# A change to a kernel

A Trainium2 kernel in raw Bass. Each change is traced through the code before it is run; then its result is given, and at the end why.

## The inputs

From the reference program:

~~~python
kernel_name = 'mk_conv_attn_hybrid_d4_conv_nhwc128_r2_65a61b'
~~~

The reference program's inputs, by name, type and shape:

~~~text
x: float32 [2, 32, 32, 64]
L0_conv_w_in: float32 [256, 64]
L0_conv_conv_w: float32 [128, 1, 3, 3]
L0_conv_conv_b: float32 [128]
L0_conv_x_proj_w: float32 [4, 40, 128]
L0_conv_dt_w: float32 [4, 128, 8]
L0_conv_dt_b: float32 [4, 128]
L0_conv_A_logs: float32 [512, 16]
L0_conv_Ds: float32 [512]
L0_conv_ln_w: float32 [128]
L0_conv_ln_b: float32 [128]
L0_conv_w_out: float32 [64, 128]
L1_conv_Wf: float32 [64, 64]
L1_conv_bf: float32 [64]
L1_conv_Wi: float32 [64, 64]
L1_conv_bi: float32 [64]
L1_conv_Wd: float32 [64, 64]
L1_conv_bd: float32 [64]
L1_conv_A_real: float32 [32, 7, 7]
L1_conv_A_imag: float32 [32, 7, 7]
L1_conv_B_real: float32 [32, 7, 7]
L1_conv_B_imag: float32 [32, 7, 7]
L2_attn_w_in: float32 [384, 64]
L2_attn_w_out: float32 [64, 128]
L2_attn_b_out: float32 [64]
L2_attn_ln_w: float32 [64]
L2_ffn_router_w: float32 [64, 8]
L2_ffn_router_b: float32 [8]
L2_ffn_expert_w: float32 [8, 64, 64]
L2_ffn_expert_b: float32 [8, 64]
L3_attn_v_matrix: float32 [4, 8, 1, 64, 64]
L3_attn_q_matrix: float32 [4, 8, 1, 64, 64]
L3_ffn_sigma: float32 [16]
L3_ffn_phi: float32 [2048, 16]
L3_ffn_M_u: float32 [4, 3, 64, 64]
L3_ffn_M_phi_plus: float32 [4, 16, 64, 64]
L3_ffn_M_phi_minus: float32 [4, 16, 64, 64]
L3_ffn_log_weights: float32 [4]
L3_ffn_gumbel: float32 [4]
~~~

## The kernel

This version passes the check below. Parts that the changes do not touch are left out, as marked.

~~~python
from contextlib import ExitStack
import numpy as np
import concourse.bass as bass
from concourse import mybir
F32 = mybir.dt.float32
F32R = mybir.dt.float32r
ALU = mybir.AluOpType
ACT = mybir.ActivationFunctionType
AX = mybir.AxisListType
ADD, SUB, MUL, MAX, MIN = ALU.add, ALU.subtract, ALU.mult, ALU.max, ALU.min
P = 128
B, H, W, C = 2, 32, 32, 64
L = H * W
HALF = L // 2
DI, NS, RANK = 128, 16, 8
DIRS = (1, 2, 3, 0)
ND = len(DIRS)
GROUPS = DI // (P // NS)
UNITS = ND * B * GROUPS
PER = B * GROUPS
C2 = C // 2
KK = 49
T2 = 16
HEADS, DH = 4, 32
QKV = 3 * HEADS * DH
TILES = 8
UN = TILES * B
E = 8
LAYERS, LH = 4, 8
KF = 16
TAPS = 3
TOE = 2 * HALF + 1
SPANS = ((0, 64), (64, 128), (128, 256), (256, 512))
LOG_RATE_MAX, STEP_MIN = 69.0, 1e-28
_o = 0
CONST = {}
# ... lines 37 to 40 left out
NCONST = _o
V_CONVB, V_D, V_LNW, V_LNB, V_BF, V_BI, V_BD, NVEC = 0, 1, 5, 6, 7, 9, 11, 13
R_BOUT, R_LNW, R_RB, R_LW, R_GU, NROW = 0, 64, 128, 136, 140, 144
STEPS = {
# ... lines 45 to 52 left out
def wait(engine, sem, value):
    if isinstance(value, int) and value <= 0:
        return
    engine.wait_ge(sem, value)
def program(nc, x_cm, consts, vec, rows, sel_c, w_in, conv_w, w_dt, w_bc, par, w_out, w_gate, ab, dft,
            w_qv, w_k, w_attn, w_router, w_expert, b_expert, v_t, q_t, phi, sigma, m_phi, m_u, out):
    with ExitStack() as ctx:
        def sb(name, shape, dtype=F32):
            return ctx.enter_context(nc.sbuf_tensor(name, shape, dtype))
        sems = {}
        def sig(name):
            if name not in sems:
                sems[name] = ctx.enter_context(nc.semaphore(name))
            return sems[name]
        steps_made = {engine: 0 for engine in STEPS}
        def step_of(name):
            return next((engine, names.index(name) + 1) for engine, names in STEPS.items() if name in names)
        def reach(name):
            engine, value = step_of(name)
            steps_made[engine] += 1
            assert steps_made[engine] == value, name
            return sig(engine + "_steps")
        def after(name):
            engine, value = step_of(name)
            return sig(engine + "_steps"), value
        ps = ctx.enter_context(nc.psum_tensor("ps", [P, 8, HALF], F32))
        def banks(a, n=2):
            return ps[:, a:a + n, :].rearrange("p a n -> p (a n)")
        cst = sb("cst", [P, NCONST])
        vecs = sb("vecs", [P, NVEC])
        rowb = sb("rowb", [P, NROW])
# ... lines 84 to 86 left out
        tok = sb("tok", [P, TILES, P])
        def con(name):
            return cst[:, CONST[name][0]:CONST[name][1]]
        ident = con("ident")
        sel = sb("sel", [P, 8, P], F32R)
# ... lines 92 to 95 left out
        AREA = 36 * L + KF
        area = sb("area", [P, AREA])
        cut = [0]
        def take(n):
            a = cut[0]
            cut[0] += n
            assert cut[0] <= AREA, cut
            return area[:, a:a + n]
# ... lines 104 to 106 left out
        decay = take(2 * L).rearrange("p (s n) -> p s n", s=2)
        drive = take(4 * L).rearrange("p (s n) -> p s n", s=4)
        state = take(8 * L).rearrange("p (s n) -> p s n", s=8)
        tz, ta, te, tw = take(L), take(L), take(L), take(L)
        ysum = (tz, ta)
        tu = tok[:].rearrange("p j n -> p (j n)")
        high = lambda t: t.bitcast(F32R)
        spec = take(2 * L).rearrange("p (r n) -> p r n", r=4)
        ai2, bi2 = (take(L).rearrange("p (r n) -> p r n", r=2) for _ in range(2))
        w_all = take(ND * 3 * P).rearrange("p (k a m) -> p k a m", k=ND, a=3)
        w_now = take(3 * P).rearrange("p (a m) -> p a m", a=3)
        x_norm = state[:, 0, :]
        response = drive[:, 0, :], drive[:, 1, :]
        sel_in = drive[:, 2, :]
        w_dt_sb = drive[0:RANK, 3, :].rearrange("p (a k m) -> p a k m", a=2, k=ND)
        w_front = state[:, 2:4, :].rearrange("p s n -> p (s n)")[:, 0:11 * DI]
        w_taps, w_in_sb = w_front[:, 0:9 * DI], w_front[:, 9 * DI:]
        convw_b = state[:, 4:6, :].rearrange("p s n -> p (s n)")[:, 0:9 * DI]
        ab_sb = state[0:2 * KK, 4:6, :].rearrange("p s n -> p (s n)")[:, 9 * DI:9 * DI + P].rearrange(
            "p (f m) -> p f m", f=2)
        dft_sb = state[:, 6:8, :]
        cut[0] = 0
        xn1, sp_f, sp_i, sp_r, sp_a, sp_x, sp_d, sp_o, sp_v, sp_m, sp_n, sp_s = (take(L) for _ in range(12))
        cut[0] = 0
        toep = take(KF * TOE).rearrange("p (k n) -> p k n", k=KF)
# ... lines 132 to 137 left out
        cut[0] = KF * TOE
# ... lines 139 to 141 left out
        cut[0] = tail
# ... lines 143 to 149 left out
        cut[0] = tail
# ... lines 151 to 155 left out
        cut[0] = KF * TOE + 4 * L
# ... lines 157 to 161 left out
        cut[0] = later
# ... lines 163 to 166 left out
        cut[0] = tail
# ... lines 168 to 175 left out
        small = sb("small", [P, 352])
# ... lines 177 to 183 left out
        phi_dram = nc.dram_tensor("phi_scaled", [2 * KF, 640], F32)
        def chainer(engine, sem):
            count = [0]
            def link(ins, hold=True):
                count[0] += 1
                ins.then_inc(sem, 1)
                if hold:
                    engine.wait_ge(sem, count[0])
            return link
        HEAD = 8
        def scan_loop(engine, slot):
            for s in range(HEAD):
                slot(0, s)
            with engine.Fori(0, ND - 1) as k:
                for s in range(HEAD, PER):
                    slot(k, s)
                for s in range(HEAD):
                    slot(k + 1, s)
            for s in range(HEAD, PER):
                slot(ND - 1, s)
        def split_slot(k, s):
            b, i = divmod(s, GROUPS)
            return B * k + b, b, i
        def following(k, b):
            return (k, 1) if b == 0 else (k + 1, 0)
        def ends(k, b):
            return isinstance(k, int) and k == ND - 1 and b == B - 1
        POOL_COLS = 160
        def recurrence(engine, link, cols):
            def pairs(t):
                return t.rearrange("p (r n) -> p r n", r=2)[:, :, cols]
            width = cols.stop - cols.start
            f, i, r, x, d, o, v, m, n = (pairs(t) for t in (sp_f, sp_i, sp_r, sp_x, sp_d, sp_o, sp_v, sp_m, sp_n))
            s, lg = pairs(sp_s), pairs(sp_a)
            def both(t):
                return t.unsqueeze(1).broadcast_to([P, 2, width])
            def tt(out, a, b, op, hold=True):
                link(engine.tensor_tensor(out, a, b, op), hold)
            engine.wait_ge(sig("gates_out"), 3)
            tt(m, both(spec[:, 2, cols]), x, MUL, False)
            tt(n, bi2[:, :, cols], x[:, ::-1, :], MUL, False)
            tt(v, r, lg, ADD)
            tt(m, m, n, ADD, False)
            engine.wait_ge(sig("gates_out"), 5)
            tt(v, v, i, MUL, False)
            tt(d, both(spec[:, 0, cols]), f, MUL, False)
            tt(o, ai2[:, :, cols], f, MUL)
            tt(v, v, m, MUL)
            for level in range(4):
                tt(m, d, v, MUL, False)
                tt(n, o, v[:, ::-1, :], MUL)
                tt(m, m, n, ADD)
                tt(v, v, m, ADD, level == 3)
                if level < 3:
                    tt(s[:, 0, :], d[:, 0, :], d[:, 1, :], ADD, False)
                    tt(s[:, 1, :], o[:, 0, :], o[:, 1, :], MUL, False)
                    tt(n, d, d, MUL)
                    tt(o, o, both(s[:, 0, :]), MUL, False)
                    tt(d, n, both(s[:, 1, :]), ADD)
        def units(t):
            return t.rearrange("p (u c) -> p u c", u=UN)
        def over(t, n):
            return t.unsqueeze(2).broadcast_to([P, t.shape[1], n])
# ... lines 247 to 249 left out
        def norm_dve(dve, link, n, src, dst):
            for u in range(UN):
                ins = dve.bn_stats(bn[:, u, :], units(src)[:, u, :])
            link(ins)
            dve.tensor_tensor(st_sum, bn[:, :, 1], bn[:, :, 4], ADD)
            link(dve.tensor_tensor(st_dif, bn[:, :, 1], bn[:, :, 4], SUB), False)
            link(dve.tensor_tensor(st_var, bn[:, :, 2], bn[:, :, 5], ADD))
            link(dve.tensor_tensor(st_dif, st_dif, st_dif, MUL))
            dve.scalar_tensor_tensor(st_var, st_dif, C / 4, st_var, MUL, ADD).then_inc(sig("norm_var"), 1)
            link(dve.scalar_tensor_tensor(units(ln_c), over(st_sum, C), -0.5, units(src), MUL, ADD))
            dve.wait_ge(sig("norm_rstd"), n)
            dve.tensor_tensor(units(dst), units(ln_c), over(st_rstd, C), MUL).then_inc(sig("normed"), 1)
        def norm_act(act, link, n):
            act.wait_ge(sig("norm_var"), n)
            link(act.activation(st_rstd, st_var, ACT.Ln, bias=eps5[:], scale=1.0 / C))
            act.activation(st_rstd, st_rstd, ACT.Exp, scale=-0.5).then_inc(sig("norm_rstd"), 1)
        def filtered(engine, k, a, s):
            wait(engine, sig("convolved"), 2 * k + s + 1)
            if s == 0 and (not isinstance(k, int) or k >= 2):
                engine.wait_ge(sig("mixed"), k - 1)
            b = 0 if engine is nc.scalar else 1
            dst, src = filt[64 * s:64 * s + 64, a, b, :], banks(2 + 2 * s)[64 * b:64 * b + 64]
            if b == 0:
                engine.activation(dst, src, ACT.Copy).then_inc(sig("filtered_0"), 1)
            else:
                engine.tensor_copy(dst, src).then_inc(sig("filtered_1"), 1)
        def filter_loop(engine, split_rows):
            def pair_of(k0, more):
                for a in range(2):
                    for s in range(2):
                        filtered(engine, k0 + a, a, s)
                    if more:
                        split_rows(k0 + 2 + a, a)
            pair_of(0, True)
            with engine.Fori(1, KF // 2 - 1) as pair:
                pair_of(2 * pair, True)
            pair_of(KF - 2, False)
        def copy_g(engine, l, copy, src):
            b = 0 if engine is nc.vector else 1
            engine.wait_ge(sig("g_done"), l + 1)
            own = slice(64 * b, 64 * b + 64)
            extra = () if b == 0 else (ACT.Copy,)
            for row in range(2):
                at = slice(64 * row, 64 * row + 64)
                copy(g_two[at, b, at], src[own, own], *extra)
            copy(g_sb[own, own], src[own, own], *extra).then_inc(sig(f"g_ready_{b}"), 1)
        block = ctx.enter_context(nc.Block())
        @block.sync
        def _(sp):
            def load(name, dst, src):
                sp.dma_start(dst, src).then_inc(sig(name), 16)
            load("x_in", x_res[:], x_cm)
            load("w_in_in", w_in_sb, w_in)
# ... lines 303 to 319 left out
            def restack(n, b):
                for what, (ready, parts) in enumerate((("delta_split", (ta, te)), ("u_split", (tu, tw)))):
                    wait(sp, sig(ready), n + 1)
                    if what == 0:
                        wait(sp, sig("steps_spread"), GROUPS * (n - 1))
                    for part, src in enumerate(parts):
                        for half in range(2):
                            sp.dma_start(stack[64 * part:64 * part + 64, b, what, half, :].bitcast(F32),
                                         src[64 * half:64 * half + 64]).then_inc(sig("stacked"), 16)
# ... lines 329 to 355 left out
        def _(pool):
# ... lines 357 to 359 left out
            pool.memset(eps8[:], 1e-8)
            pool.memset(eps5[:], 1e-5).then_inc(sig("eps_set"), 1)
            pool.wait_ge(sig("w_in_in"), 16)
            pool.wait_ge(sig("conv_w_in"), 16)
            pool.tensor_tensor(w_taps.rearrange("p (t d) -> p t d", t=9), w_in_sb[:, 0:DI].unsqueeze(1).broadcast_to([P, 9, DI]),
                               convw_b.rearrange("p (t d) -> p t d", t=9), MUL).then_inc(sig("taps_ready"), 1)
            pool.memset(sig_sb[:, 1:2], 0.25).then_inc(sig("quarter"), 1)
            pool.wait_ge(sig("quarter"), 1)
            pool.wait_ge(sig("sigma_in"), 16)
            pool.wait_ge(sig("phi_in"), 16)
            link(pool.tensor_tensor(sig_sb[:, 2:3], sig_sb[:, 0:1], sig_sb[:, 1:2], ALU.pow))
            pool.tensor_scalar(phi_sb, phi_sb, sig_sb[:, 2:3], None, MUL).then_inc(sig("phi_scaled"), 1)
            def rest(n):
                wait(pool, sig("w_rest"), n + 1)
                pool.tensor_tensor(te, te, tw, ADD).then_inc(sig("rest_ready"), 1)
            def low(n):
                wait(pool, sig("delta_high"), n + 1)
                pool.tensor_tensor(high(te), tz, ta, SUB).then_inc(sig("delta_split"), 1)
            def slot(k, s):
                n, b, i = split_slot(k, s)
                if i == 0:
                    wait(pool, sig("c_ready"), n + 1)
                wait(pool, sig("scanned"), GROUPS * n + i + 1)
                pool.tensor_tensor(state[:, i % 8, :], state[:, i % 8, :], c_rep[:, b, :],
                                   MUL).then_inc(sig("weighed"), 1)
                if i == 5 and not ends(k, b):
                    rest(n + 1)
                if i == 7 and not ends(k, b):
                    low(n + 1)
            rest(0)
            low(0)
            scan_loop(pool, slot)
            recurrence(pool, link, slice(HALF - POOL_COLS, HALF))
            pool.sem_inc(sig("pool_recurred"), 1)
            def of_span(g):
                return w_seg.rearrange("p k (g e) -> p k g e", g=4)[:, :, g, :]
            pool.wait_ge(*after("attn_done"))
            for i in range(4):
                plus, minus = (m_in[:, i % 2, s].rearrange("p (k e) -> p k e", k=KF) for s in range(2))
                pool.wait_ge(sig("m_weighted"), 2 * (i + 1))
                ins = pool.tensor_tensor(of_span(3 - i), plus, minus, ADD)
                if i:
                    link(ins)
                    ins = pool.tensor_tensor(of_span(3 - i), of_span(3 - i), of_span(4 - i), ADD)
# ... lines 404 to 415 left out
            def weights(k, a):
                if not isinstance(k, int) or k >= 2:
                    pool.wait_ge(sig("mixed"), k - 1)
                pool.tensor_copy(w_work[:, a:a + 1, :], w_seg[:, bass.ds(k, 1), :]).then_inc(sig("w_work_set"), 1)
# ... lines 420 to 426 left out
        def _(act):
# ... lines 428 to 431 left out
            link(act.activation(small[:, 4:5], small[:, 3:4], ACT.Ln, bias=eps5[:]))
            act.activation(small[:, 5:6], small[:, 4:5], ACT.Exp, scale=-0.5).then_inc(sig("gn_rstd"), 1)
            act.wait_ge(sig("gn_out"), 1)
            for b in range(B):
                own = slice(64 * b, 64 * b + 64)
                act.activation(pads[b][own, 1:33, 1:33], x_norm[own].rearrange("p (h w) -> p h w", h=H),
                               ACT.Copy).then_inc(sig("x_high"), 1)
            act.wait_ge(sig("taps_ready"), 1)
            act.activation(front_hl[:, 0, :], w_front, ACT.Copy).then_inc(sig("front_high"), 1)
            act.wait_ge(sig("w_dt_done"), 1)
            act.activation(w_all[:, :, 0, :], ps[:, 6, :].rearrange("p (a m) -> p a m", a=ND),
                           ACT.Copy).then_inc(sig("w_dt_ready"), 1)
            act.wait_ge(sig("par_min"), 1)
            act.activation(par_sb[:, :, 0:16], par_sb[:, :, 0:16], ACT.Exp).then_inc(sig("par_exp"), 1)
            def set_weights(k):
                act.activation(w_now.unsqueeze(1), w_all[:, bass.ds(k, 1), :, :],
                               ACT.Copy).then_inc(sig("w_now_set"), 1)
                act.activation(bias_now[:].unsqueeze(1), par_sb[:, bass.ds(k, 1), 16:17],
                               ACT.Copy).then_inc(sig("bias_set"), 1)
            def set_rates(k):
                wait(act, sig("decayed"), PER * k)
                act.activation(par_now[:].unsqueeze(1), par_sb[:, bass.ds(k, 1), 0:16],
                               ACT.Copy).then_inc(sig("rates_set"), 1)
            def soft(n, k, b, step):
                if step == "z":
                    wait(act, sig("projected"), 3 * n + 1)
                    wait(act, sig("stacked"), 128 * n)
                    wait(act, sig("bias_set"), k + 1)
                    act.activation(tz, banks(6), ACT.Identity, bias=bias_now[:]).then_inc(sig("tz_ready"), 1)
                    act.activation(ta, banks(6), ACT.Abs, bias=bias_now[:]).then_inc(sig("abs_ready"), 1)
                elif step == "exp":
                    wait(act, sig("abs_ready"), n + 1)
                    act.activation(te, ta, ACT.Exp, scale=-1.0).then_inc(sig("exp_ready"), 1)
                elif step == "one_plus":
                    wait(act, sig("exp_ready"), n + 1)
                    act.activation(tw, te, ACT.Identity, bias=1.0).then_inc(sig("w_ready"), 1)
                elif step == "log":
                    wait(act, sig("w_ready"), n + 1)
                    act.activation(ta, tw, ACT.Ln).then_inc(sig("log_ready"), 1)
                elif step == "rest":
                    wait(act, sig("log_ready"), n + 1)
                    act.activation(tw, tw, ACT.Identity, bias=1.0, scale=-1.0).then_inc(sig("w_rest"), 1)
                elif step == "b":
                    wait(act, sig("projected"), 3 * n + 2)
                    act.activation(b_rep[:, b, :], banks(6), ACT.Copy).then_inc(sig("b_ready"), 1)
                elif step == "delta":
                    wait(act, sig("delta_ready"), n + 1)
                    act.activation(high(ta), tz, ACT.Copy).then_inc(sig("delta_high"), 1)
                elif step == "u":
                    wait(act, sig("u_ready"), n + 1)
                    act.activation(high(tu), tw, ACT.Copy).then_inc(sig("u_high"), 1)
                elif step == "c":
                    wait(act, sig("projected"), 3 * n + 3)
                    act.activation(c_rep[:, b, :], banks(6), ACT.Copy).then_inc(sig("c_ready"), 1)
            soft_at = {2: ["z"], 3: ["exp"], 4: ["one_plus"], 5: ["log"], 6: ["rest", "b"], 8: ["delta"],
                       9: ["u"], 10: ["c"]}
            def slot(k, s):
# ... lines 489 to 493 left out
                act.activation(decay[:, i % 2, :], banks(0), ACT.Exp,
                               scale=par_now[:, i:i + 1]).then_inc(sig("decayed"), 1)
                nk, nb = following(k, b)
                for step in soft_at.get(i, []) if not ends(k, b) else []:
                    soft(n + 1, nk, nb, step)
                if i == 4:
                    pk, pb = (k - 1, 1) if b == 0 else (k, 0)
                    if not isinstance(pk, int) or 0 <= pk < ND - 1:
                        wait(act, sig("summed"), 4 * n)
                        act.activation(xs[:, pb, bass.ds(pk, 1), :], banks(4).unsqueeze(1),
                                       ACT.Copy).then_inc(sig("y_free"), 1)
                if s == 12 and not (isinstance(k, int) and k == ND - 1):
                    set_weights(k + 1)
# ... lines 507 to 514 left out
            act.wait_ge(sig("vecs_in"), 16)
            def conv_out(b):
                act.wait_ge(sig("conv_done"), b + 1)
                act.activation(xs[:, b, 3, :], banks(0), ACT.Silu,
                               bias=vecs[:, V_CONVB:V_CONVB + 1]).then_inc(sig("xc_ready"), 1)
            def gate_out(b):
                act.wait_ge(sig("z_done"), b + 1)
                act.activation(z_gate[:, b, :], banks(6), ACT.Silu).then_inc(sig("z_ready"), 1)
            conv_out(0)
            gate_out(0)
            act.preload_act_table_set("natural_log_exp_and_others")
            for step in ("z", "exp", "one_plus", "log", "rest", "b"):
                soft(0, 0, 0, step)
            act.wait_ge(sig("spec_done"), 1)
            act.activation(spec[:, 0:2, :], ps[:, 2:4, :], ACT.Copy)
            act.activation(spec[:, 2:4, :], ps[:, 4:6, :], ACT.Copy, scale=0.1).then_inc(sig("spec_out"), 1)
            act.wait_ge(sig("spec_out"), 1)
            act.activation(response[0], spec[:, 0:2, :].rearrange("p r n -> p (r n)"),
                           ACT.Square).then_inc(sig("spec_sq"), 1)
            act.wait_ge(sig("phi_out"), 16)
            for step in ("delta", "u"):
                soft(0, 0, 0, step)
            act.wait_ge(sig("mag_sq"), 1)
            mag, scale, scale_b = response[0][:, 0:HALF], response[1][:, 0:HALF], response[1][:, HALF:L]
            link(act.activation(scale, mag, ACT.Ln, bias=eps8[:]))
            link(act.activation(mag, scale, ACT.Exp, scale=0.5))
            act.activation(scale_b, mag, ACT.Ln, bias=eps8[:])
            link(act.activation(scale, mag, ACT.Exp, scale=-1.0))
            act.activation(scale, scale, ACT.Ln, bias=1.0).then_inc(sig("scale_logs"), 1)
            soft(0, 0, 0, "c")
            act.wait_ge(sig("scale_sum"), 1)
            act.activation(scale, scale, ACT.Exp, scale=-1.0).then_inc(sig("scale_exp"), 1)
            act.wait_ge(sig("sel_in"), 16)
            act.activation(sel[:].rearrange("p v m -> p (v m)"), sel_in, ACT.Copy).then_inc(sig("sel_ready"), 1)
            act.wait_ge(*after("pick_logits"))
            act.activation(small[:, 40:44], small[:, 36:40], ACT.Exp, bias=small[:, 45:46]).then_inc(reach("pick_exp"), 1)
            for dst, r in ((bi2, 3), (ai2, 1)):
                if r == 1:
                    act.wait_ge(sig("spec_ready"), 1)
                act.activation(dst[:, 0, :], spec[:, r, :], ACT.Copy, scale=-1.0)
                act.activation(dst[:, 1, :], spec[:, r, :], ACT.Copy)
            act.preload_act_table_set("silu_and_others")
            conv_out(1)
            gate_out(1)
            act.preload_act_table_set("natural_log_exp_and_others")
            act.sem_inc(sig("y_free"), 1)
            scan_loop(act, slot)
            squares = (te, tw)
            for b in range(B):
                act.wait_ge(sig("y_centered"), b + 1)
                act.activation(squares[b], ysum[b], ACT.Square).then_inc(sig("y_squares"), 1)
            for b in range(B):
                act.wait_ge(sig("y_var"), b + 1)
                link(act.activation(squares[b], banks(4 + 2 * b), ACT.Ln, bias=eps5[:]))
                act.activation(squares[b], squares[b], ACT.Exp, scale=-0.5).then_inc(sig("y_rstd"), 1)
            for b in range(B):
                act.wait_ge(sig("y_normed"), b + 1)
                act.activation(ysum[b], ysum[b], ACT.Identity, bias=vecs[:, V_LNB:V_LNB + 1],
                               scale=vecs[:, V_LNW:V_LNW + 1]).then_inc(sig("y_affine"), 1)
            act.wait_ge(sig("gn_var"), 2)
            link(act.activation(small[:, 4:5], small[:, 3:4], ACT.Ln, bias=eps5[:]))
            act.activation(small[:, 5:6], small[:, 4:5], ACT.Exp, scale=-0.5).then_inc(sig("gn_rstd"), 1)
            def pairs(t):
                return t.rearrange("p (r n) -> p r n", r=2)
# ... lines 579 to 583 left out
            link(act.activation(sp_a, sp_a, ACT.Exp, scale=-1.0))
            act.activation(sp_a, sp_a, ACT.Ln, bias=1.0).then_inc(sig("gates_out"), 1)
            act.wait_ge(sig("gates_done"), 2)
            act.activation(sp_x, banks(6), ACT.Copy).then_inc(sig("gates_out"), 2)
# ... lines 588 to 594 left out
            act.preload_act_table_set("natural_log_exp_and_others")
            def to_tokens(n, dst, first=2):
                act.wait_ge(sig("turned"), n)
                act.activation(dst, banks(first), ACT.Copy).then_inc(sig("turned_out"), 1)
            to_tokens(1, tok_flat)
            norm_act(act, link, 1)
# ... lines 601 to 608 left out
            act.wait_ge(*after("q_shifted"))
            act.activation(q_e, q_e, ACT.Exp).then_inc(reach("q_exp"), 1)
            act.wait_ge(*after("k_turned"))
            act.activation(k_tok, ps[:, 4:8, :].rearrange("p a n -> p (a n)"), ACT.Copy).then_inc(reach("k_tok_ready"), 1)
# ... lines 613 to 617 left out
            act.wait_ge(*after("r_shifted"))
            act.activation(gates[:, 0:P], gates[:, 0:P], ACT.Exp).then_inc(reach("r_exp"), 1)
            for i in range(4):
                act.wait_ge(sig(f"m_in_{i % 2}"), 16 * (i // 2 + 1))
                act.wait_ge(*after("picked"))
                for s in range(2):
                    at = 56 + 4 * s + i
                    act.activation(m_in[:, i % 2, s], m_in[:, i % 2, s], ACT.Copy,
                                   scale=small[:, at:at + 1]).then_inc(sig("m_weighted"), 1)
            act.wait_ge(*after("g_turned"))
            act.activation(gates[:, 5 * P:6 * P], ps[:, 3, 0:P], ACT.Copy).then_inc(reach("g_t_ready"), 1)
# ... lines 629 to 632 left out
            for l in range(LAYERS):
# ... lines 634 to 637 left out
                if l == 0:
                    act.wait_ge(sig("ar_in"), 16)
                    for i in range(4):
                        act.activation(ar_in[:, i, :], ar_in[:, i, :], ACT.Copy,
                                       scale=small[:, 56 + i:57 + i]).then_inc(sig("ar_weighted"), 1)
                if l < LAYERS - 1:
                    copy_g(act, l + 1, act.activation, ps[:, 7, 0:P])
# ... lines 645 to 653 left out
            def toep_high(k, a):
                if not isinstance(k, int) or k >= 2:
                    act.wait_ge(sig("convolved"), 2 * k - 2)
                act.activation(toep_hl[:, a, 0:1, :], toep[:, bass.ds(k, 1), :], ACT.Copy).then_inc(sig("toep_high"), 1)
# ... lines 658 to 668 left out
        def _(dve):
            link = chainer(dve, sig("dve_step"))
            pair_ps = ps[:, 7, 0:2]
            def group_norm(x, n):
                for h in range(2):
                    link(dve.bn_stats(small[:, 8 + 6 * h:14 + 6 * h], x[:, h * HALF:(h + 1) * HALF]))
                dve.bn_aggr(small[:, 0:2], small[:, 8:20]).then_inc(sig("gn_stats"), 1)
                dve.wait_ge(sig("gn_pair"), n)
                link(dve.tensor_copy(small[:, 20:22], pair_ps))
                link(dve.tensor_tensor(small[:, 2:3], small[:, 0:1], small[:, 20:21], SUB))
                dve.scalar_tensor_tensor(small[:, 3:4], small[:, 2:3], small[:, 2:3], small[:, 21:22],
                                         MUL, ADD).then_inc(sig("gn_var"), 1)
                dve.wait_ge(sig("gn_rstd"), n)
            dve.wait_ge(sig("x_in"), 16)
            group_norm(x_res, 1)
            dve.tensor_scalar(x_norm, x_res[:], small[:, 20:21], small[:, 5:6], SUB, MUL).then_inc(sig("gn_out"), 1)
            for b in range(B):
                own, other = slice(64 * b, 64 * b + 64), slice(64 * (1 - b), 64 * (1 - b) + 64)
                dve.wait_ge(sig("x_high"), b + 1)
                dve.tensor_tensor(pads[b][other, 1:33, 1:33], x_norm[own].rearrange("p (h w) -> p h w", h=H),
                                  pads[b][own, 1:33, 1:33].bitcast(F32), SUB).then_inc(sig("x_low"), 1)
            dve.wait_ge(sig("front_high"), 1)
            dve.tensor_tensor(front_hl[:, 1, :], w_front, front_hl[:, 0, :].bitcast(F32), SUB).then_inc(sig("front_low"), 1)
            dve.wait_ge(sig("par_in"), 16)
            rates = par_sb[:, :, 0:16]
            dve.tensor_scalar(rates, rates, LOG_RATE_MAX, None, MIN).then_inc(sig("par_min"), 1)
            dve.wait_ge(sig("par_exp"), 1)
            dve.tensor_scalar(rates, rates, -1.0, None, MUL).then_inc(sig("par_neg"), 1)
            dve.wait_ge(sig("vecs_in"), 16)
            link(dve.tensor_reduce(small[:, 24:25], vecs[:, V_D:V_D + 4], AX.X, ADD))
            link(dve.tensor_scalar(small[:, 26:28], vecs[:, V_BF:V_BF + 2], 2.0, None, ADD))
            def finish_soft(n, k, b, step):
                if step == 0:
                    wait(dve, sig("tz_ready"), n + 1)
                    wait(dve, sig("log_ready"), n + 1)
                    dve.scalar_tensor_tensor(tz, tz, STEP_MIN, ta, MAX, ADD).then_inc(sig("soft_sum"), 1)
                elif step == 1:
                    wait(dve, sig("soft_sum"), n + 1)
                    wait(dve, sig("rest_ready"), n + 1)
                    dve.tensor_tensor(tz, tz, te, ADD).then_inc(sig("delta_ready"), 1)
                elif step == 2:
                    wait(dve, sig("delta_ready"), n + 1)
                    dve.tensor_tensor(tw.unsqueeze(1), tz.unsqueeze(1),
                                      xs[:, b, bass.ds(k, 1), :], MUL).then_inc(sig("u_ready"), 1)
                elif step == 3:
                    wait(dve, sig("u_high"), n + 1)
                    dve.tensor_tensor(high(tw), tw, tu, SUB).then_inc(sig("u_split"), 1)
            def drive_unit(n, b, i):
                if i == 0:
                    wait(dve, sig("b_ready"), n + 1)
                wait(dve, sig("drives_spread"), GROUPS * n + i + 1)
                wait(dve, sig("scanned"), GROUPS * n + i - 3)
                dve.tensor_tensor(drive[:, i % 4, :], banks(2), b_rep[:, b, :], MUL).then_inc(sig("driven"), 1)
            def slot(k, s):
                n, b, i = split_slot(k, s)
# ... lines 724 to 737 left out
            def outputs(b):
                dve.wait_ge(sig("summed"), 4 * (B * (ND - 1) + b + 1))
                dve.scalar_tensor_tensor(ysum[b], xs[:, b, 3, :], small[:, 24:25], banks(4),
                                         MUL, ADD).then_inc(sig("y_last"), 1)
            def scan_orders(b):
                dve.wait_ge(sig("xc_ready"), b + 1)
                nat = xs[:, b, 3, :]
                turned_grid = nat.rearrange("p (h w) -> p w h", h=H)
                dve.tensor_copy(xs[:, b, 0, :].rearrange("p (w h) -> p w h", w=W), turned_grid)
                dve.tensor_copy(xs[:, b, 1, :], nat[:, ::-1])
                dve.tensor_copy(xs[:, b, 2, :].rearrange("p (w h) -> p w h", w=W),
                                turned_grid[:, ::-1, ::-1]).then_inc(sig("orders_ready"), 1)
            scan_orders(0)
            dve.wait_ge(sig("orders_ready"), 1)
            for step in range(3):
                finish_soft(0, 0, 0, step)
            pair_sum = lambda t: dve.tensor_tensor(t[:, 0:HALF], t[:, 0:HALF], t[:, HALF:L], ADD)
            dve.wait_ge(sig("spec_sq"), 1)
            pair_sum(response[0]).then_inc(sig("mag_sq"), 1)
            finish_soft(0, 0, 0, 3)
            dve.wait_ge(sig("scale_logs"), 1)
            pair_sum(response[1]).then_inc(sig("scale_sum"), 1)
            logits, peak, probs, hard = small[:, 36:40], small[:, 44:45], small[:, 40:44], small[:, 48:52]
            rank = con("rank")
            dve.wait_ge(sig("rows_in"), 16)
            dve.wait_ge(sig("consts_in"), 16)
            link(dve.tensor_tensor(logits, rowb[:, R_LW:R_LW + 4], rowb[:, R_GU:R_GU + 4], ADD))
            link(dve.tensor_reduce(peak, logits, AX.X, MAX))
            dve.tensor_scalar(small[:, 45:46], peak, -1.0, None, MUL).then_inc(reach("pick_logits"), 1)
            dve.wait_ge(*after("pick_exp"))
            link(dve.tensor_reduce(peak, probs, AX.X, ADD))
            link(dve.reciprocal(peak, peak))
            link(dve.tensor_scalar(probs, probs, peak, None, MUL))
            link(dve.tensor_reduce(peak, probs, AX.X, MAX))
            link(dve.tensor_scalar(hard, probs, peak, None, ALU.is_equal))
            link(dve.tensor_tensor(hard, hard, rank[:, 4:8], MUL))
            link(dve.tensor_reduce(peak, hard, AX.X, MAX))
            link(dve.tensor_scalar(hard, hard, peak, None, ALU.is_equal))
            link(dve.tensor_tensor(hard, hard, probs, SUB))
            link(dve.tensor_tensor(small[:, 56:60], hard, probs, ADD))
            dve.tensor_scalar(small[:, 60:64], small[:, 56:60], con("sign"), None, MUL).then_inc(reach("picked"), 1)
            dve.wait_ge(sig("scale_exp"), 1)
            for r in range(2):
                ins = dve.scalar_tensor_tensor(spec[:, r, :], response[1][:, 0:HALF], 0.95, spec[:, r, :], MUL, MUL)
            ins.then_inc(sig("spec_ready"), 1)
            scan_orders(1)
            dve.wait_ge(sig("z_done"), 2)
            drive_unit(0, 0, 0)
            scan_loop(dve, slot)
            outputs(1)
            dve.wait_ge(sig("y_free"), B * (ND - 1) + 1)
            for b in range(B):
                y = ysum[b]
                grid = y.rearrange("p (h w) -> p h w", h=H)
                turned = xs[:, b, 0, :].rearrange("p (w h) -> p h w", w=W)
                turned_back = xs[:, b, 2, :].rearrange("p (w h) -> p h w", w=W)[:, ::-1, ::-1]
                link(dve.tensor_tensor(grid, grid, turned, ADD))
                link(dve.tensor_tensor(y, y, xs[:, b, 1, ::-1], ADD))
                dve.tensor_tensor(grid, grid, turned_back, ADD).then_inc(sig("y_ready"), 1)
            for b in range(B):
                dve.wait_ge(sig("y_mean"), b + 1)
                dve.tensor_tensor(ysum[b], ysum[b], banks(2 * b), SUB).then_inc(sig("y_centered"), 1)
            for b in range(B):
                dve.wait_ge(sig("y_rstd"), b + 1)
# ... lines 802 to 807 left out
            group_norm(x_res, 2)
            dve.tensor_scalar(xn1, x_res[:], small[:, 20:21], small[:, 5:6], SUB, MUL).then_inc(sig("gn_out"), 1)
            recurrence(dve, link, slice(0, HALF - POOL_COLS))
            dve.sem_inc(sig("dve_recurred"), 1)
# ... lines 812 to 818 left out
            link(dve.tensor_reduce(small[:, 128:129], ps[:, 4:8, :].rearrange("p a n -> p (a n)"), AX.X, MAX))
            dve.tensor_scalar(small[:, 129:130], small[:, 128:129], -1.0, None, MUL).then_inc(reach("k_max"), 1)
            q_heads = qv[:, :, 0:P].rearrange("p u (h d) -> p u h d", h=HEADS)
            q_st = small[:, 136:200]
# ... lines 823 to 825 left out
            link(dve.tensor_reduce(q_st.rearrange("p (u h) -> p u h", u=UN), q_heads, AX.X, MAX))
            dve.tensor_tensor(q_sh, q_heads, q_rep, SUB).then_inc(reach("q_shifted"), 1)
            dve.wait_ge(*after("q_exp"))
            link(dve.tensor_reduce(q_st, q_e.rearrange("p (g d) -> p g d", d=DH), AX.X, ADD))
# ... lines 830 to 834 left out
            dve.wait_ge(*after("ctx_done"))
            dve.tensor_tensor(ctx_m, ps[:, 4, 0:P], con("heads"), MUL).then_inc(reach("ctx_ready"), 1)
            dve.wait_ge(*after("mix_done"))
            dve.tensor_scalar(mix_m, ps[:, 5, 0:C], small[:, 131:132], None, MUL).then_inc(reach("mix_ready"), 1)
            def row(col, n=C):
                return rowb[:, col:col + n].unsqueeze(1).broadcast_to([P, UN, n])
# ... lines 841 to 853 left out
            link(dve.tensor_reduce(top, lg, AX.X, MAX))
            dve.tensor_tensor(lg, lg, over(top, E), SUB).then_inc(reach("r_shifted"), 1)
            dve.wait_ge(*after("r_exp"))
            def first_best(dst, src, best):
                link(dve.tensor_reduce(best, src, AX.X, MAX))
                link(dve.tensor_tensor(dst, src, over(best, E), ALU.is_equal))
                link(dve.tensor_tensor(dst, dst, ranks, MUL))
                link(dve.tensor_reduce(den, dst, AX.X, MAX))
                link(dve.tensor_tensor(dst, dst, over(den, E), ALU.is_equal))
# ... lines 863 to 871 left out
            for u in range(UN):
# ... lines 873 to 876 left out
                if u >= 1:
                    dve.wait_ge(sig("weighted"), u)
                    dve.tensor_reduce(units(xn)[:, u - 1, :], prod[:, (u - 1) % 2, :].rearrange(
                        "p (e c) -> p c e", e=E), AX.X, ADD).then_inc(sig("expert_sum"), 1)
                    dve.wait_ge(sig("expert_sum"), u)
            dve.wait_ge(sig("weighted"), UN)
# ... lines 883 to 912 left out
            def toep_low(k, a):
                dve.wait_ge(sig("toep_high"), k + 1)
                dve.tensor_tensor(toep_hl[:, a, 1:2, :], toep[:, bass.ds(k, 1), :],
                                  toep_hl[:, a, 0:1, :].bitcast(F32), SUB).then_inc(sig("toep_low"), 1)
# ... lines 917 to 925 left out
            def half(ap, h):
                return ap[:, h * HALF:(h + 1) * HALF]
            def pair_mean(n):
                pe.wait_ge(sig("gn_stats"), n)
                pe.matmul(ps[:, 7, 0:2], con("pair"), small[:, 0:2], start=True, stop=True).then_inc(sig("gn_pair"), 1)
# ... lines 931 to 937 left out
            def convolution(b, h):
                for t in range(9):
                    dy, dx = divmod(t, 3)
                    for part in range(2):
                        mm = pe.matmul(ps[:, h, :], front_hl[:, part, t * DI:(t + 1) * DI],
                                       pads[b][:, 16 * h + dy:16 * h + dy + 16, dx:dx + W],
                                       start=(t + part == 0), stop=(t + part == 9))
                if h == 1:
                    mm.then_inc(sig("conv_done"), 1)
            def gate(b):
                for h in range(2):
                    for part in range(2):
                        mm = pe.matmul(ps[:, 6 + h, :], front_hl[:, part, 10 * DI:11 * DI],
                                       pads[b][:, 16 * h + 1:16 * h + 17, 1:1 + W], start=(part == 0), stop=(part == 1))
                mm.then_inc(sig("z_done"), 1)
            def project(n, k, b, what, h):
                if h == 0:
                    if what == 0:
                        wait(pe, sig("w_now_set"), k + 1)
                        wait(pe, sig("c_ready"), n)
                    else:
                        wait(pe, sig(("abs_ready", "b_ready")[what - 1]), n + 1)
                mm = pe.matmul(ps[:, 6 + h, :].unsqueeze(1), w_now[:, what, :],
                               xs[:, b, bass.ds(k, 1), h * HALF:(h + 1) * HALF], start=True, stop=True)
                if h == 1:
                    mm.then_inc(sig("projected"), 1)
            def spread(n, b, i):
                u = GROUPS * n + i
                if i == 0:
                    wait(pe, sig("stacked"), 128 * (n + 1))
                j, v = i % 4, i // 4
                for what, used, spread_out in ((1, "driven", "drives_spread"), (0, "decayed", "steps_spread")):
                    wait(pe, sig(used), u)
                    for h in range(2):
                        mm = pe.matmul(ps[:, 2 * what + h, :], sel[:, 4 * (j % 2) + v, :],
                                       stack[:, b, what, j // 2, h * HALF:(h + 1) * HALF],
                                       start=True, stop=True)
                    mm.then_inc(sig(spread_out), 1)
            def sum_states(n, b, v, h, free=None):
                if h == 0:
                    wait(pe, sig("weighed"), GROUPS * n + 4 * v + 4)
                    if v == 0:
                        free()
                for j in range(4):
                    mm = pe.matmul(ps[32 * j:32 * j + 32, 4 + h, :], red[:, v, :],
                                   state[:, (4 * v + j) % 8, h * HALF:(h + 1) * HALF],
                                   start=(v == 0), stop=(v == 3))
                if h == 1:
                    mm.then_inc(sig("summed"), 1)
# ... lines 987 to 990 left out
                def free():
                    if ends(k, b):
                        pe.wait_ge(sig("y_last"), 1)
                    else:
                        wait(pe, sig("y_free"), n + 1)
# ... lines 996 to 1068 left out
            def turn(src, bank):
                for j in range(TILES):
                    mm = pe.transpose(ps[:, bank + j // 4, (j % 4) * P:(j % 4 + 1) * P], src(j), ident)
                mm.then_inc(sig("turned"), 1)
            def tile(t):
                return lambda j: t[:, j * P:(j + 1) * P]
# ... lines 1075 to 1236 left out
    def part(name):
        return c[:, CONST[name][0]:CONST[name][1]]
# ... lines 1239 to 1242 left out
    sel = np.stack([(p[:, None] % 64 - 8 * v) == p[None, :] // NS for v in range(8)], 1).astype(np.float32)
# ... lines 1244 to 1259 left out
def layouts(i):
    two = lambda a: np.concatenate([a, a], 0)
    d = list(DIRS)
    def blocks(a):
        out = np.zeros((B, C) + a.shape[1:-1] + (B, a.shape[-1]), np.float32)
        for b in range(B):
            out[b, ..., b, :] = a
        return out.reshape((P,) + a.shape[1:-1] + (B * a.shape[-1],))
    def heads(a):
        return a.reshape(LAYERS, 4, 2, C, C).transpose(2, 4, 0, 1, 3).reshape(P, LAYERS, 4, C)
    w_qkv = i["L2_attn_w_in"].T
    consts, sel, dft = constants()
# ... lines 1272 to 1276 left out
    for col, name in ((V_BF, "bf"), (V_BI, "bi"), (V_BD, "bd")):
        vec[:, col:col + 2] = np.tile(i["L1_conv_" + name].reshape(2, C2).T, (4, 1))
# ... lines 1279 to 1319 left out
_OUT = ((P, TILES * P), "float32")
def kernel(**inputs):
    import concourse.bacc as _bacc
    from concourse.bass_utils import run_bass_kernel_spmd as _run
    arrays = {f"in_{k}_dram": np.ascontiguousarray(v) for k, v in
              layouts({k: np.asarray(v) for k, v in inputs.items()}).items()}
    nc = _bacc.Bacc("TRN2", target_bir_lowering=False, num_devices=1)
    args = [nc.dram_tensor(k, a.shape, mybir.dt.from_np(a.dtype), kind="ExternalInput").ap()
            for k, a in arrays.items()]
    out = nc.dram_tensor("out_0_dram", _OUT[0], F32, kind="ExternalOutput").ap()
    program(nc, *args, out)
    got = _run(nc, [arrays], core_ids=[0]).results[0]["out_0_dram"]
    return got[::-1].reshape(P, 4, 2, B, C).transpose(3, 1, 0, 2, 4).reshape(B, H, W, C)
~~~

## The check

Each version is built for the chip and then run in the instruction-level simulator with its race detector on. The run must end, and the outputs must be finite and agree with the reference within bounds. A version can fail by a data race, a semaphore race, a deadlock, NaN or inf, wrong values, a read of memory that it has not written, or a refusal by the build. The simulator fills memory that was never written with NaN and refuses most reads of bytes that still belong to an earlier tile. The race detector takes semaphore waits and drains, with what follows from them, as order. Queue order serves between TensorE's matmuls and transposes, except in the row-tile case below; on another engine it does not order a compute instruction's write after an earlier compute instruction's read, whatever the distance. It also counts as data races, when nothing orders them, two engines on one PSUM bank and 32-partition quadrant, reads included; two matmuls from different row tiles of one tiling mode into one bank and quadrant; and two Pool instructions in which different Q7 cores both read or both write the same 16 partitions, the cores being counted from each operand's start partition. A wait on an engine's compute instruction covers its earlier compute instructions. Most reads of SBUF or PSUM bytes last written under another tensor's name are refused, padding included.

## Change 1, to the kernel above

~~~diff
--- before.py
+++ after.py
@@ -116,7 +116,7 @@
         w_all = take(ND * 3 * P).rearrange("p (k a m) -> p k a m", k=ND, a=3)
         w_now = take(3 * P).rearrange("p (a m) -> p a m", a=3)
         x_norm = state[:, 0, :]
-        response = drive[:, 0, :], drive[:, 1, :]
+        response = state[:, 6, :], state[:, 7, :]
         sel_in = drive[:, 2, :]
         w_dt_sb = drive[0:RANK, 3, :].rearrange("p (a k m) -> p a k m", a=2, k=ND)
         w_front = state[:, 2:4, :].rearrange("p s n -> p (s n)")[:, 0:11 * DI]
@@ -369,6 +369,8 @@
             pool.wait_ge(sig("phi_in"), 16)
             link(pool.tensor_tensor(sig_sb[:, 2:3], sig_sb[:, 0:1], sig_sb[:, 1:2], ALU.pow))
             pool.tensor_scalar(phi_sb, phi_sb, sig_sb[:, 2:3], None, MUL).then_inc(sig("phi_scaled"), 1)
+            pool.wait_ge(sig("sel_in"), 16)
+            pool.tensor_copy(sel[:].rearrange("p v m -> p (v m)"), sel_in).then_inc(sig("sel_ready"), 1)
             def rest(n):
                 wait(pool, sig("w_rest"), n + 1)
                 pool.tensor_tensor(te, te, tw, ADD).then_inc(sig("rest_ready"), 1)
@@ -388,6 +390,10 @@
                     low(n + 1)
             rest(0)
             low(0)
+            for dst, r, ready in ((bi2, 3, "spec_out"), (ai2, 1, "spec_ready")):
+                pool.wait_ge(sig(ready), 1)
+                pool.tensor_scalar(dst[:, 0, :], spec[:, r, :], -1.0, None, MUL)
+                pool.tensor_copy(dst[:, 1, :], spec[:, r, :]).then_inc(sig("signed"), 1)
             scan_loop(pool, slot)
             recurrence(pool, link, slice(HALF - POOL_COLS, HALF))
             pool.sem_inc(sig("pool_recurred"), 1)
@@ -532,8 +538,13 @@
             act.activation(response[0], spec[:, 0:2, :].rearrange("p r n -> p (r n)"),
                            ACT.Square).then_inc(sig("spec_sq"), 1)
             act.wait_ge(sig("phi_out"), 16)
-            for step in ("delta", "u"):
+            for step in ("delta", "u", "c"):
                 soft(0, 0, 0, step)
+            act.preload_act_table_set("silu_and_others")
+            conv_out(1)
+            gate_out(1)
+            act.preload_act_table_set("natural_log_exp_and_others")
+            act.sem_inc(sig("y_free"), 1)
             act.wait_ge(sig("mag_sq"), 1)
             mag, scale, scale_b = response[0][:, 0:HALF], response[1][:, 0:HALF], response[1][:, HALF:L]
             link(act.activation(scale, mag, ACT.Ln, bias=eps8[:]))
@@ -541,23 +552,10 @@
             act.activation(scale_b, mag, ACT.Ln, bias=eps8[:])
             link(act.activation(scale, mag, ACT.Exp, scale=-1.0))
             act.activation(scale, scale, ACT.Ln, bias=1.0).then_inc(sig("scale_logs"), 1)
-            soft(0, 0, 0, "c")
             act.wait_ge(sig("scale_sum"), 1)
             act.activation(scale, scale, ACT.Exp, scale=-1.0).then_inc(sig("scale_exp"), 1)
-            act.wait_ge(sig("sel_in"), 16)
-            act.activation(sel[:].rearrange("p v m -> p (v m)"), sel_in, ACT.Copy).then_inc(sig("sel_ready"), 1)
             act.wait_ge(*after("pick_logits"))
             act.activation(small[:, 40:44], small[:, 36:40], ACT.Exp, bias=small[:, 45:46]).then_inc(reach("pick_exp"), 1)
-            for dst, r in ((bi2, 3), (ai2, 1)):
-                if r == 1:
-                    act.wait_ge(sig("spec_ready"), 1)
-                act.activation(dst[:, 0, :], spec[:, r, :], ACT.Copy, scale=-1.0)
-                act.activation(dst[:, 1, :], spec[:, r, :], ACT.Copy)
-            act.preload_act_table_set("silu_and_others")
-            conv_out(1)
-            gate_out(1)
-            act.preload_act_table_set("natural_log_exp_and_others")
-            act.sem_inc(sig("y_free"), 1)
             scan_loop(act, slot)
             squares = (te, tw)
             for b in range(B):
@@ -755,8 +753,6 @@
             dve.wait_ge(sig("spec_sq"), 1)
             pair_sum(response[0]).then_inc(sig("mag_sq"), 1)
             finish_soft(0, 0, 0, 3)
-            dve.wait_ge(sig("scale_logs"), 1)
-            pair_sum(response[1]).then_inc(sig("scale_sum"), 1)
             logits, peak, probs, hard = small[:, 36:40], small[:, 44:45], small[:, 40:44], small[:, 48:52]
             rank = con("rank")
             dve.wait_ge(sig("rows_in"), 16)
@@ -776,13 +772,15 @@
             link(dve.tensor_tensor(hard, hard, probs, SUB))
             link(dve.tensor_tensor(small[:, 56:60], hard, probs, ADD))
             dve.tensor_scalar(small[:, 60:64], small[:, 56:60], con("sign"), None, MUL).then_inc(reach("picked"), 1)
+            scan_orders(1)
+            dve.wait_ge(sig("z_done"), 2)
+            drive_unit(0, 0, 0)
+            dve.wait_ge(sig("scale_logs"), 1)
+            pair_sum(response[1]).then_inc(sig("scale_sum"), 1)
             dve.wait_ge(sig("scale_exp"), 1)
             for r in range(2):
                 ins = dve.scalar_tensor_tensor(spec[:, r, :], response[1][:, 0:HALF], 0.95, spec[:, r, :], MUL, MUL)
             ins.then_inc(sig("spec_ready"), 1)
-            scan_orders(1)
-            dve.wait_ge(sig("z_done"), 2)
-            drive_unit(0, 0, 0)
             scan_loop(dve, slot)
             outputs(1)
             dve.wait_ge(sig("y_free"), B * (ND - 1) + 1)
~~~

### Trace

1. The diff, hunk by hunk.
 - `response` moves from `drive[:, 0, :], drive[:, 1, :]` to `state[:, 6, :], state[:, 7, :]`, the bytes of `dft_sb`.
 - Pool gains `wait_ge(sig("sel_in"), 16)` and a `tensor_copy` into `sel`, incrementing `sel_ready`, placed before `rest(0)`.
 - Pool gains a loop before `scan_loop`, writing `bi2` after `spec_out` and `ai2` after `spec_ready`, incrementing `signed`.
 - Act: `soft(..., "c")`, `conv_out(1)`, `gate_out(1)`, both table preloads and `sem_inc(y_free)` move ahead of `wait_ge(mag_sq, 1)`.
 - Act loses the old `c` step, the `sel` copy, the `ai2`/`bi2` copies and the old place of `conv_out(1)`.
 - DVE loses `wait_ge(scale_logs)` and `pair_sum(response[1])` before the pick block.
 - DVE gains, after `picked`: `scan_orders(1)`, the `z_done` wait, `drive_unit(0, 0, 0)`, then the `scale_logs` wait and `pair_sum(response[1])` with `scale_sum`. The spectral scaling follows.

2. Response in `state[:, 6:8]`. Does the first write hit `dft_sb` while TensorE still reads it? The Square into `response[0]` comes after `act.wait_ge(sig("spec_done"), 1)` and `spec_out`. The producer of `spec_done` is in a left-out part, but the name and the evacuation of banks 2 to 5 that follows say that the spectral matmuls precede it. No printed line shows a later reader of `dft_sb`.

3. End of life of response. The DVE scan writes `state[:, 6, :]` at unit 6 and `state[:, 7, :]` at unit 7. The last reader of `response[1]` is the DVE `scalar_tensor_tensor` pair carrying `spec_ready`. Queue order on DVE does not order that write after the read. Units 1 to 7 use `driven` values above 1, produced after the pair, and a wait on one would cover the earlier reads; the scan's own waits are in the left-out slot lines. Act's last reads of `mag` precede `scale_logs`, for which DVE waits. Nothing printed fails here.

4. The Pool copy to `sel`. Source `sel_in` is `drive[:, 2, :]`, 1024 fp32 per partition; destination is 8 × 128 = 1024 in F32R. Both are in SBUF, so Pool may touch them. Its first overwrite is `drive_unit` with i = 2, which waits `drives_spread` ≥ 3, an event behind PE's use of `sel`. PE's wait on `sel_ready` is left out, but the semaphore name and count of 1 are kept. The load of `sel_in` is issued in left-out SP lines.

5. The Pool loop for `bi2` and `ai2`. `bi2[:, 0, :]` takes `-spec[:, 3, :]` and `bi2[:, 1, :]` takes `spec[:, 3, :]`, 512 columns each. `spec_out` is on Act's write of `spec[:, 2:4, :]`. `ai2` reads `spec[:, 1, :]` after DVE's `spec_ready`. The readers are in `recurrence`, past `summed`, whose chain runs through `weighed`, later Pool instructions. So the writes are covered for both DVE and Pool.

6. Act's moved front part. `soft(0,0,0,"c")` waits `projected` ≥ 3; PE's third projection needs `b_ready` ≥ 1, which Act issued earlier. `conv_out(1)` waits `conv_done` ≥ 2 and `gate_out(1)` waits `z_done` ≥ 2. Neither visibly depends on the Act instructions now behind them. The `sel` copy they might have been waiting behind is now on Pool. PE's exact order at that place is left out, so nothing is claimed beyond this.

7. The semaphores of the magnitude and pick chain, in Act's new order:
 - wait `mag_sq` ≥ 1
 - Ln, Exp, Ln, Exp, Ln, incrementing `scale_logs`
 - `act.wait_ge(sig("scale_sum"), 1)`
 - Exp, incrementing `scale_exp`
 - `act.wait_ge(*after("pick_logits"))`
 - Exp with `reach("pick_exp")`

8. DVE's new order over the same names:
 - `pair_sum(response[0])`, incrementing `mag_sq`
 - `finish_soft(0, 0, 0, 3)`
 - logits, peak, `reach("pick_logits")`
 - `dve.wait_ge(*after("pick_exp"))`
 - the pick block, ending with `reach("picked")`
 - `scan_orders(1)`, wait `z_done` ≥ 2, `drive_unit(0, 0, 0)`
 - wait `scale_logs` ≥ 1, then `pair_sum(response[1])`, incrementing `scale_sum`

9. Can both sequences finish? With `mag_sq` = 1, Act reaches `scale_logs` = 1 and stops at `scale_sum` ≥ 1, value 0. DVE issues `pick_logits` and stops at `after("pick_exp")`. That increment comes from Act's Exp on `small[:, 40:44]`, which stands after the `scale_sum` wait. The only printed increment of `scale_sum` is DVE's `pair_sum(response[1])`, which stands after the `pick_exp` wait. Each engine waits for an instruction behind the other's wait.

10. Might the `pick_exp` wait be met otherwise? `step_of` returns `names.index(name) + 1`, at least 1, and `reach` asserts that exactly that many Act steps have been made when `pick_exp` is issued. So `act_steps` is one short until `pick_exp` itself completes. `scale_sum` could only come from another increment in a left-out line, but in the code before the change it was the DVE pair sum that met this wait, and its name occurs nowhere else in print. Before the change `scale_sum` preceded the pick block on DVE, so the cycle did not exist.

11. Does order within an engine allow a way round? Each engine has its own instruction stream, and the Trainium skill's PSUM page calls the ScalarE and VectorE queues strict FIFO. Nothing behind the wait can pass it. Pool then also stands at `spec_ready` ≥ 1, and the scans never begin.

12. Weighing. The accesses of steps 2 to 6 show no certain race on printed lines. The cycle of steps 7 to 9 holds on every schedule: Act at `scale_sum`, DVE at `pick_exp`. The forecast is that the run stops early with the engines waiting on each other, before any output is written.

Verdict before the run: it deadlocks (chance of passing: 2 in 100).

### Result

The version deadlocked.

~~~text
DeadlockException: Deadlock detected!
simulate(): machine quiescent with 21 timeline(s) still parked — deadlock:
  core 0 I-1367: parked on SemWait { wait: SyncWait { sync_type: semaphore, id: 197, ant_name: Some("scalar_steps"), wait_mode: sem_ge_imm, wait_value: Some(1), wait_reg: None }, receive_overhead_ns: 7 }
  core 0 I-209: parked on SemWait { wait: SyncWait { sync_type: semaphore, id: 149, ant_name: Some("spec_ready"), wait_mode: sem_ge_imm, wait_value: Some(1), wait_reg: None }, receive_overhead_ns: 35 }
[cut]
~~~

## Trying a fix

Step 9 found this fault. I-1367, parked on `scalar_steps` at value 1, is DVE's wait for `pick_exp`; I-209, parked on `spec_ready` at 1, is Pool's wait, as step 11 foresaw. Act's `pick_exp` must move ahead of its `scale_sum` wait; its place after `scale_logs` keeps DVE's new order.

~~~diff
--- before.py
+++ after.py
@@ -553,8 +553,8 @@
             link(act.activation(scale, mag, ACT.Exp, scale=-1.0))
             act.activation(scale, scale, ACT.Ln, bias=1.0).then_inc(sig("scale_logs"), 1)
+            act.wait_ge(*after("pick_logits"))
+            act.activation(small[:, 40:44], small[:, 36:40], ACT.Exp, bias=small[:, 45:46]).then_inc(reach("pick_exp"), 1)
             act.wait_ge(sig("scale_sum"), 1)
             act.activation(scale, scale, ACT.Exp, scale=-1.0).then_inc(sig("scale_exp"), 1)
-            act.wait_ge(*after("pick_logits"))
-            act.activation(small[:, 40:44], small[:, 36:40], ACT.Exp, bias=small[:, 45:46]).then_inc(reach("pick_exp"), 1)
             scan_loop(act, slot)
             squares = (te, tw)
~~~

DVE reaches `pick_logits` after `mag_sq` and `u_high`, both met without `scale_sum`. Act then issues `pick_exp`, still its first step, and DVE runs on to `scale_sum`. Two hidden risks remain: PE's left-out waits before `drives_spread`, which now precedes `scale_sum`, and the left-out readers of `state[:, 6:8]`, where `response` now lies. The printed chains through `stacked` and `driven` seem to cover the moved accesses, so passing is more likely than not. Chance of passing: 77 in 100.

The patched version passed the check.

The pass confirms that the swap cures the cycle; the patched version was not run on a chip. It gives up no part of the change and adds no order between the engines: DVE issues `pick_logits` before `scale_sum` anyway. The cause's "must move" is too strong, since DVE's pick block could instead follow its `pair_sum(response[1])`. Naming I-1367 and I-209 as DVE's and Pool's rests on left-out lines and is likely.

## Why change 1 failed

The rule comes from the code: two in-order streams deadlock when each waits for an increment that stands behind the other's wait. Before the change, DVE issued `pair_sum(response[1])` ahead of its pick block, so Act passed its `scale_sum` wait and reached `pick_exp`. A chip would hang too: the Trainium skill's page on debugging hangs lists an unsatisfiable set of semaphore waits as a cause (not run).

The trace in hindsight. The forecast was right. Step 9 decided it, on the lists of steps 7 and 8. Step 10's claim that `act_steps` stays one short holds in substance, but the message prints the semaphore as `scalar_steps`, so that name is false. Steps 2, 3, 4 and 6 leaned on left-out PE, SP and slot lines; the patched version keeps those accesses and passes, which settles them for the simulator only.

To carry over. When blocks of a two-engine handshake are reordered on one or both engines, list each engine's waits and increments in the new order and check that no wait needs an increment standing behind the other engine's blocked wait.
